# Last attention group: the first two probability blocks and the second half of V turned on the vector engine instead of the tensor engine

A Trainium2 kernel in raw Bass, reviewed for correctness before it was run.

## The reference

~~~python
import numpy as np
import jax
import jax.numpy as jnp
def _softmax(x, axis=-1):
    return jax.nn.softmax(x, axis=axis)
def _gelu(x):
    return jax.nn.gelu(x, approximate=True)
def _silu(x):
    return jax.nn.silu(x)
def _sigmoid(x):
    return jax.nn.sigmoid(x)
def _layernorm(x, axis=-1, eps=1e-05):
    m = jnp.mean(x, axis=axis, keepdims=True)
    v = jnp.var(x, axis=axis, keepdims=True)
    return (x - m) / jnp.sqrt(v + eps)
def _scatter_add(tgt, idx, src, axis=0):
    return tgt.at[idx].add(src)
def _segment_sum(src, seg, n):
    return jax.ops.segment_sum(src, seg, n)
kernel_name = 'mk_decoder_preln_d1_seqx_r8_2d640b'
def setup_inputs(seed: int=0):
    np.random.seed(seed)
    _w = jnp.asarray
    def _rec_inputs():
        import jax
        import jax.numpy as jnp
        _rk = jax.random.key(seed)
        x = 0.0001212 + 1 * jax.random.normal(jax.random.fold_in(_rk, 1), (8, 128, 512), jnp.float32)
        _lenS = 128 - jax.random.randint(jax.random.fold_in(_rk, 7), (8,), 0, max(1, 128 // 4) + 1, jnp.int32)
        _lenS2 = 128 - jax.random.randint(jax.random.fold_in(_rk, 8), (8,), 0, max(1, 128 // 4) + 1, jnp.int32)
        _ctx_4096P = jax.random.normal(jax.random.fold_in(_rk, 11), (8, 16, 512), jnp.float32)
        _ctx_4096c = jax.random.dirichlet(jax.random.fold_in(_rk, 511), 0.3 * jnp.ones((16,), jnp.float32), (8, 128))
        _ctx_4096t = jnp.einsum('bsk,bkd->bsd', _ctx_4096c, _ctx_4096P)
        _ctx_4096t = _ctx_4096t * jax.lax.rsqrt(jnp.mean(jnp.square(_ctx_4096t)) + 1e-12) * 0.953939
        ctx_4096 = -0.000125008 + 0.999885 * (_ctx_4096t + 0.3 * jax.random.normal(jax.random.fold_in(_rk, 611), (8, 128, 512), jnp.float32))
        return (x, ctx_4096)
    x, ctx_4096 = _rec_inputs()
    def _L0_attn_setup():
        import jax, jax.numpy as jnp
        import numpy as np
        NUM_HEADS = 32
        NUM_KV_HEADS = 8
        HEAD_DIM = 128
        key = jax.random.key(seed)
        ks = jax.random.split(key, 5)
        B, S, H = (2, 256, 512)
        Dq = NUM_HEADS * HEAD_DIM
        Dkv = NUM_KV_HEADS * HEAD_DIM
        return {'hidden_states': jax.random.normal(ks[0], (B, S, H), jnp.float32), 'w_q': jax.random.normal(ks[1], (H, Dq), jnp.float32) * 0.02, 'w_k': jax.random.normal(ks[2], (H, Dkv), jnp.float32) * 0.02, 'w_v': jax.random.normal(ks[3], (H, Dkv), jnp.float32) * 0.02, 'w_o': jax.random.normal(ks[4], (Dq, H), jnp.float32) * 0.02}
    _L0_attn_all = _L0_attn_setup()
    _L0_attn_in = {k: v for k, v in _L0_attn_all.items() if k in ('w_q', 'w_k', 'w_v', 'w_o')}
    del _L0_attn_all
    def _L0_xattn_setup():
        import jax, jax.numpy as jnp
        import numpy as np
        N, C, S = (16, 64, 512)
        rng = jax.random.key(seed)
        k1, k2, k3 = jax.random.split(rng, 3)
        return {'key': jax.random.normal(k1, (N, C, S), dtype=jnp.float32), 'value': jax.random.normal(k2, (N, C, S), dtype=jnp.float32), 'query': jax.random.normal(k3, (N, C, S), dtype=jnp.float32)}
    _L0_xattn_all = _L0_xattn_setup()
    _L0_xattn_in = {k: v for k, v in _L0_xattn_all.items() if k in ()}
    del _L0_xattn_all
    def _L0_ffn_setup():
        import jax, jax.numpy as jnp
        import numpy as np
        HIDDEN = 512
        INTER = 1376
        GROUPSIZE = 128
        PACK = 8
        def dequant_gptq(qweight, scales, zeros, groupsize):
            K = qweight.shape[0] * PACK
            N = qweight.shape[1]
            k = jnp.arange(K)
            q = qweight[k // PACK, :] >> (k % PACK * 4)[:, None] & 15
            n = jnp.arange(N)
            z = zeros[:, n // PACK] >> (n % PACK * 4)[None, :] & 15
            s = scales.astype(jnp.float32)
            zp = (z.astype(jnp.float32) + 1.0) * s
            g = k // groupsize
            return q.astype(jnp.float32) * s[g] - zp[g]
        key = jax.random.key(seed)
        ks = jax.random.split(key, 11)
        imax = 2147483647
        G_h = HIDDEN // GROUPSIZE
        G_i = (INTER + GROUPSIZE - 1) // GROUPSIZE
        x = (jax.random.normal(ks[0], (2, 256, HIDDEN), dtype=jnp.float32) * 0.5).astype(jnp.float16)
        return {'x': x, 'gate_qweight': jax.random.randint(ks[1], (HIDDEN // PACK, INTER), 0, imax, dtype=jnp.int32), 'gate_scales': (jax.random.uniform(ks[2], (G_h, INTER), dtype=jnp.float32) * 0.01 + 0.001).astype(jnp.float16), 'gate_zeros': jax.random.randint(ks[3], (G_h, INTER // PACK), 0, imax, dtype=jnp.int32), 'up_qweight': jax.random.randint(ks[4], (HIDDEN // PACK, INTER), 0, imax, dtype=jnp.int32), 'up_scales': (jax.random.uniform(ks[5], (G_h, INTER), dtype=jnp.float32) * 0.01 + 0.001).astype(jnp.float16), 'up_zeros': jax.random.randint(ks[6], (G_h, INTER // PACK), 0, imax, dtype=jnp.int32), 'down_qweight': jax.random.randint(ks[7], (INTER // PACK, HIDDEN), 0, imax, dtype=jnp.int32), 'down_scales': (jax.random.uniform(ks[8], (G_i, HIDDEN), dtype=jnp.float32) * 0.01 + 0.001).astype(jnp.float16), 'down_zeros': jax.random.randint(ks[9], (G_i, HIDDEN // PACK), 0, imax, dtype=jnp.int32)}
    _L0_ffn_all = _L0_ffn_setup()
    _L0_ffn_in = {k: v for k, v in _L0_ffn_all.items() if k in ('gate_qweight', 'gate_scales', 'gate_zeros', 'up_qweight', 'up_scales', 'up_zeros', 'down_qweight', 'down_scales', 'down_zeros')}
    del _L0_ffn_all
    return {'x': x, 'ctx_4096': ctx_4096, 'L0_attn_w_q': _L0_attn_in['w_q'], 'L0_attn_w_k': _L0_attn_in['w_k'], 'L0_attn_w_v': _L0_attn_in['w_v'], 'L0_attn_w_o': _L0_attn_in['w_o'], 'L0_ffn_gate_qweight': _L0_ffn_in['gate_qweight'], 'L0_ffn_gate_scales': _L0_ffn_in['gate_scales'], 'L0_ffn_gate_zeros': _L0_ffn_in['gate_zeros'], 'L0_ffn_up_qweight': _L0_ffn_in['up_qweight'], 'L0_ffn_up_scales': _L0_ffn_in['up_scales'], 'L0_ffn_up_zeros': _L0_ffn_in['up_zeros'], 'L0_ffn_down_qweight': _L0_ffn_in['down_qweight'], 'L0_ffn_down_scales': _L0_ffn_in['down_scales'], 'L0_ffn_down_zeros': _L0_ffn_in['down_zeros']}
def reference(x, ctx_4096, L0_attn_w_q, L0_attn_w_k, L0_attn_w_v, L0_attn_w_o, L0_ffn_gate_qweight, L0_ffn_gate_scales, L0_ffn_gate_zeros, L0_ffn_up_qweight, L0_ffn_up_scales, L0_ffn_up_zeros, L0_ffn_down_qweight, L0_ffn_down_scales, L0_ffn_down_zeros):
    import jax
    import jax.numpy as jnp
    def _L0_attn_ref(hidden_states, w_q, w_k, w_v, w_o):
        import jax, jax.numpy as jnp
        import numpy as np
        NUM_HEADS = 32
        NUM_KV_HEADS = 8
        HEAD_DIM = 128
        B, S, _ = hidden_states.shape
        Hq, Hkv, D = (NUM_HEADS, NUM_KV_HEADS, HEAD_DIM)
        g = Hq // Hkv
        scale = D ** (-0.5)
        q = (hidden_states @ w_q).reshape(B, S, Hkv, g, D)
        k = (hidden_states @ w_k).reshape(B, S, Hkv, D)
        v = (hidden_states @ w_v).reshape(B, S, Hkv, D)
        scores = jnp.einsum('bqhgd,bkhd->bhgqk', q, k) * scale
        causal = jnp.tril(jnp.ones((S, S), dtype=bool))
        scores = jnp.where(causal, scores, -jnp.inf)
        probs = jax.nn.softmax(scores.astype(jnp.float32), axis=-1).astype(q.dtype)
        attn = jnp.einsum('bhgqk,bkhd->bqhgd', probs, v)
        attn = attn.reshape(B, S, Hq * D)
        return attn @ w_o
    def _L0_xattn_ref(key, value, query):
        import jax, jax.numpy as jnp
        import numpy as np
        N, C, S = (16, 64, 512)
        KC = key.shape[1]
        sim = jnp.einsum('ncs,nds->ncd', key, query) * KC ** (-0.5)
        sim = jax.nn.softmax(sim, axis=1)
        context = jnp.einsum('ncd,nds->ncs', sim, value)
        return context
    def _L0_ffn_ref(x, gate_qweight, gate_scales, gate_zeros, up_qweight, up_scales, up_zeros, down_qweight, down_scales, down_zeros):
        import jax, jax.numpy as jnp
        import numpy as np
        HIDDEN = 512
        INTER = 1376
        GROUPSIZE = 128
        PACK = 8
        def dequant_gptq(qweight, scales, zeros, groupsize):
            K = qweight.shape[0] * PACK
            N = qweight.shape[1]
            k = jnp.arange(K)
            q = qweight[k // PACK, :] >> (k % PACK * 4)[:, None] & 15
            n = jnp.arange(N)
            z = zeros[:, n // PACK] >> (n % PACK * 4)[None, :] & 15
            s = scales.astype(jnp.float32)
            zp = (z.astype(jnp.float32) + 1.0) * s
            g = k // groupsize
            return q.astype(jnp.float32) * s[g] - zp[g]
        B, S, H = x.shape
        x2 = x.reshape(-1, H).astype(jnp.float32)
        Wg = dequant_gptq(gate_qweight, gate_scales, gate_zeros, GROUPSIZE)
        Wu = dequant_gptq(up_qweight, up_scales, up_zeros, GROUPSIZE)
        Wd = dequant_gptq(down_qweight, down_scales, down_zeros, GROUPSIZE)
        gate = x2 @ Wg
        up = x2 @ Wu
        inter = gate * jax.nn.sigmoid(gate) * up
        out = (inter @ Wd).astype(jnp.float16)
        return out.reshape(B, S, H)
    x = x + _L0_attn_ref(_layernorm(x, axis=-1), L0_attn_w_q, L0_attn_w_k, L0_attn_w_v, L0_attn_w_o)
    x = x + _L0_xattn_ref(ctx_4096, ctx_4096, _layernorm(x, axis=-1))
    x = x + _L0_ffn_ref(_layernorm(x, axis=-1), L0_ffn_gate_qweight, L0_ffn_gate_scales, L0_ffn_gate_zeros, L0_ffn_up_qweight, L0_ffn_up_scales, L0_ffn_up_zeros, L0_ffn_down_qweight, L0_ffn_down_scales, L0_ffn_down_zeros)
    return x
_drawn_inputs = setup_inputs
def setup_inputs(seed=0):
    import zlib
    import numpy as np
    out = dict(_drawn_inputs(seed))
    spreads = {}
    factors = {}
    for name, (base, spread) in spreads.items():
        noise = np.random.default_rng([zlib.crc32(name.encode()), seed]).standard_normal(out[name].shape)
        drawn = base * np.exp(spread * noise) if base else spread * noise
        out[name] = jnp.asarray(drawn.astype(out[name].dtype))
    for name, factor in factors.items():
        out[name] = (out[name] * factor).astype(out[name].dtype)
    return out
~~~

## The kernel before

This version passed the check below.

Parts that the change does not touch are left out, as marked.

~~~python
from contextlib import ExitStack
import numpy as np
import concourse.bass as bass
from concourse import mybir
ALU = mybir.AluOpType
ACT = mybir.ActivationFunctionType
AX_X = mybir.AxisListType.X
F32 = mybir.dt.float32
F32R = mybir.dt.float32r
F16 = mybir.dt.float16
I32 = mybir.dt.int32
I8 = mybir.dt.int8
P = 128
EPS = 1e-5
MASKED = -1e30
NIBBLES = 8
PRIME = 2
def decoder_kernel(nc, x, ctx_in, ctx_turned, w_q, w_k, w_v, w_o,
                   gate_q, gate_s, gate_z, up_q, up_s, up_z, down_q, down_s, down_z, out):
    NB, S, H = x.shape
    T = NB * S
    HC = H // P
    NG = w_k.shape[1] // P
    HG = w_q.shape[1] // w_k.shape[1]
    HALF = 512
    NH = T // HALF
    BH = HALF // S
    INTER = gate_q.shape[1]
    NT = (INTER + P - 1) // P
    SCALE = float(P) ** -0.5
    assert S == P and H == HALF and NH == 2 and HG == 4 and NG % 2 == 0
    HBLK = ["k", "v"] + [f"q{j}" for j in range(HG)]
    BLOCKS = [(u, 1) for u in HBLK] + [(u, 0) for u in HBLK]
    NBLK = len(BLOCKS)
    FILL = {0: [0], 1: [1, 2], 2: [3, 4], 3: [5], 4: [6], 5: [7], 6: [8], 7: [9], 8: [10], 10: [11]}
    TURN_V = {1: (1, 0, 4), 2: (1, 4, 9), 3: (1, 9, 13), 4: (1, 13, 16), 8: (0, 0, 4), 9: (0, 4, 10), 10: (0, 10, 16)}
    SPLIT_V = {5: 1, 11: 0}
    UNPACK = {0: 1, 9: 2, 10: 3}
    TURN, PV, OUT, ADD = 1, 2, 3, 4
    SLOTS = NB + OUT
    LAST_FILL = {0: [0, 1], 1: [2, 3], 2: [4], 3: [5]}
    LAST_TURN_V = 1
    LAST_SLOTS = NB + 1
    AT_NORM2, AT_SIM, AT_NORM3 = 3, 4, 6
    EARLY = 4
    STRIPS = 2 * HC + (NT + 1) // 2
    STEPS = 2
    STRIP_LOADS = 16 * 2
    QUAD = 32
    WORDS = 8
    assert STRIPS == 2 * (NG - 1) and 2 * H <= INTER and INTER % (2 * NIBBLES) == 0
    RING_GU, RING_D, RING_I, LAG = 4, 3, 3, 2
    SPLIT = {0: ["o0", "o1"], 1: ["o2", "o3"], 2: ["k"], 3: ["v"], 4: ["q0"], 5: ["q1"], 6: ["q2"], 7: ["q3"]}
    FIRST_UNITS = len(HBLK)
    UNITS = len(HBLK) + HG
    FIRST_DVE = (1, 3)
    WARM_FIRST, WARM_NEXT = 15, {0: 6, 3: 4}
    with ExitStack() as stack:
        def sem(name):
            return stack.enter_context(nc.semaphore(name))
        def allocator(scope):
            return lambda name, shape, dt=F32: scope.enter_context(nc.sbuf_tensor(name, shape, dt))
        sb = allocator(stack)
# ... lines 64 to 100 left out
        psum = stack.enter_context(nc.psum_tensor("psum", [P, 8, HALF], F32))
        BK_S, BK_T, BK_PV, BK_O, BK_VT, BK_PROJ = 0, 2, 4, 6, 1, (3, 5)
        BK_XT, BK_XS, BK_XC, BK_FT = BK_VT, 7, 3, 5
        zeros_gu = nc.dram_tensor("zeros_gu", [2, z_rows[0], WORDS * NIBBLES], I32)
        zeros_d = nc.dram_tensor("zeros_d", [z_rows[1], WORDS * NIBBLES], I32)
        unpacked_w = nc.dram_tensor("unpacked_w", [STRIPS, P, INTER], F32)
        with ExitStack() as scope:
# ... lines 108 to 124 left out
            vt = sb("vt", [P, 2, HALF])
            v_raw = sb("v_raw", [P, BH, P])
            v_hi = sb("v_hi", [P, NB, P], F32R)
            v_lo = sb("v_lo", [P, NB, P], F32R)
            probs = sb("probs", [P, 2, HG, P])
            pt = sb("pt", [P, HG, P])
            pt_hi = sb("pt_hi", [P, HG, P], F32R)
            pt_lo = sb("pt_lo", [P, HG, P], F32R)
            at_hi = sb("at_hi", [P, 2, HG, P], F32R)
            at_lo = sb("at_lo", [P, 2, HG, P], F32R)
# ... lines 135 to 235 left out
        FIRST_BLOCKS = len(HBLK)
        CTX_BLOCKS = NG * NBLK
        LAST = NG - 1
        ATT = NG * NB
        TILE_LOADS = 16 * 2
        GU = 2 * HC
        GU_AT = (0, 1, 2, 3, 5, 6, 8, 9)
        D_AT = (4, 10, 7, 11)
        ACT_AT = (0, 1, 4, 7)
        LAST_WINDOW = NT + LAG - 2
# ... lines 246 to 263 left out
        LATE = BH + 1
# ... lines 265 to 270 left out
        SUMS_BEFORE = 2 * (NT - LAG - 1)
        Y_POOL = (3, 6)
        FIRST_TURN = (BK_T, BK_VT, BK_PV, BK_O, BK_T, BK_VT, BK_T, BK_VT)
# ... lines 274 to 404 left out
        def _(pe):
            for s in (score_done, pt_done, pv_done, o_done):
                pe.sem_inc(s, PRIME)
            def passes(dst, a_hi, a_lo, b_hi, b_lo, start, stop):
                pe.matmul(dst, a_hi, b_hi, start=start, stop=False)
# ... lines 410 to 415 left out
            def project(unit, n, bank):
                hi, lo = weight(unit)
                cols = slice(n * HALF, (n + 1) * HALF)
                for c in range(HC):
                    mm = passes(psum[:, bank, :], hi[:, c, :], lo[:, c, :], xt_hi[:, c, cols],
# ... lines 421 to 437 left out
            def project_first(unit, bank):
                hi, lo = weight(unit)
                cols = slice(0, HALF)
                pe.wait_ge(w_hi, 1)
                pe.wait_ge(ln_hi[0], BH - 1)
# ... lines 443 to 467 left out
            def out_heads(g, u):
                step = g * NB
                pe.wait_ge(atlo_ready, step + u + 1 + PRIME)
                pe.wait_ge(w_lo, g * UNITS + FIRST_UNITS + HG)
                pe.wait_ge(o_added, step + u + PRIME - (g is not LAST))
                for j in range(HG):
                    mm = passes(psum[:, out_bank(g, u), :], at_hi[:, u % 2, j, :], at_lo[:, u % 2, j, :],
                                wo_hi[:, j, :], wo_lo[:, j, :], j == 0, j == HG - 1)
                mm.then_inc(o_done, 1)
            def cross_scores(b):
                if 0 <= b < NB:
                    pe.wait_ge(ln_hi[1], b + 1)
                    pe.wait_ge(ld_cxt, 16 * 2)
                    if b >= 1:
                        pe.wait_ge(xs_exp, b)
                    for c in range(HC):
                        mm = pe.matmul(psum[:, BK_XS, 0:P], query_t[:, b % 2, c, :],
                                       cxt[:, c, b * P:(b + 1) * P], start=(c == 0), stop=(c == HC - 1))
                    mm.then_inc(xs_done, 1)
            def turn_queries(b):
                if 0 <= b < NB:
                    pe.wait_ge(ln_ready[1], b + 1)
                    if b >= 1:
                        pe.wait_ge(ln_hi[1], b)
                    else:
                        pe.wait_ge(vt_lo, NG * NH)
                    turn_tile(BK_XT, xn[:, b % 2, :]).then_inc(ln_turned[1], 1)
            def cross_output(b):
                if 0 <= b < NB:
                    pe.wait_ge(xs_prob, b + 1)
                    pe.wait_ge(ld_cx, 16)
                    if b == 0:
                        pe.wait_ge(proj_out, CTX_BLOCKS)
                    else:
                        pe.wait_ge(x_added, b)
                    pe.matmul(psum[:, BK_XC, :], xprobs[:, b % 2, :], cx[:, b, :],
                              start=True, stop=True).then_inc(xc_done, 1)
            def turn_third(b):
                if 0 <= b < NB:
                    pe.wait_ge(ln_ready[2], b + 1)
                    if b >= LATE:
                        pe.wait_ge(ln_lo[2], b - 1)
                        pe.wait_ge(ln_hi[1], NB)
                    elif b >= 1:
                        pe.wait_ge(ln_lo[2], b)
                    else:
                        pe.wait_ge(proj_out, CTX_BLOCKS)
                    turn_tile(third_bank(b), xm[:, b % 2, :]).then_inc(ln_turned[2], 1)
            def scores(g, t):
                step, blocks = g * NB, g * NBLK + FIRST_BLOCKS
                pe.wait_ge(masked, step + t + PRIME)
                pe.wait_ge(proj_out, blocks + (0 if t < BH else len(HBLK)))
                for j in range(HG):
# ... lines 521 to 523 left out
                mm.then_inc(score_done, 1)
            def turn_values(g, n):
                pe.wait_ge(proj_out, g * NBLK + FIRST_BLOCKS + BLOCKS.index(("v", n)) + 1)
                pe.wait_ge(vt_lo, g * NH + (2 - n))
                turn_v(n)
            def fill(g, i):
# ... lines 530 to 535 left out
            def values(g, u):
                step = g * NB
                pe.wait_ge(ptlo_ready, step + u + 1 + PRIME)
                pe.wait_ge(vt_lo, g * NH + (1 if u < BH else 2))
                pe.wait_ge(atlo_ready, step + u + PRIME)
                passes(psum[:, BK_PV, :], v_hi[:, u, :], v_lo[:, u, :],
                       pt_hi[:].rearrange("p a b -> p (a b)"), pt_lo[:].rearrange("p a b -> p (a b)"),
                       True, True).then_inc(pv_done, 1)
            def group(g):
                for t in range(SLOTS):
                    if t < NB:
                        scores(g, t)
                    for i in FILL.get(t, ()):
                        fill(g, i)
                    if t == NB + 1:
                        out_heads(g, t - OUT)
                    if PV <= t < NB + PV:
                        values(g, t - PV)
                    if t >= OUT and t != NB + 1:
                        out_heads(g, t - OUT)
            def last_group():
                step = LAST * NB
                for t in range(LAST_SLOTS):
                    if t < NB:
                        scores(LAST, t)
                    if t >= 1:
                        u = t - 1
                        if u == 0:
                            pe.wait_ge(o_added, step + PRIME)
                        pe.wait_ge(prob_ready, step + u + 1)
                        pe.wait_ge(ptlo_ready, step + u + PRIME)
                        for j in range(HG):
                            mm = pe.transpose(psum[:, BK_T, j * P:(j + 1) * P], probs[:, u % 2, j, :], ident[:])
                        mm.then_inc(pt_done, 1)
                    if t == LAST_TURN_V:
                        turn_values(LAST, 1)
                    for i in LAST_FILL.get(t, ()):
                        fill(LAST, i)
                    cross_scores(t - AT_SIM)
                    if t >= EARLY:
                        out_heads(LAST, t - 2)
                    if t >= 1:
                        values(LAST, t - 1)
                    if 2 <= t < EARLY:
                        out_heads(LAST, t - 2)
                    turn_third(t - AT_NORM3)
                    turn_queries(t - AT_NORM2)
                    cross_output(t - AT_SIM)
            with pe.Fori(0, LAST) as g:
                group(g)
            last_group()
            def part_free(n, k):
                if (n, k) >= (0, HC):
                    done, count = copied(*part_ahead(n, k))
                    pe.wait_ge(done, count)
            def gate_up_half(n, c, m, k, h):
                w, r = width(n), n % RING_GU
                cols = slice(h * HALF, (h + 1) * HALF)
                dst = psum[0:w, 2 * (k % HC) + h, :]
                pe.matmul(dst, gw[:, r, m, c, 0:w], ft_hi[:, c, cols], start=True, stop=False)
                return pe.matmul(dst, gw[:, r, m, c, 0:w], ft_lo[:, c, cols], start=False, stop=True)
            def gate_up(n, c, m):
                k = gu_at(n, 2 * c + m)
                if c == 0 and m == 0:
                    pe.wait_ge(ld_gu[n % RING_GU], (n // RING_GU + 1) * TILE_LOADS)
                part_free(n, k)
                for h in range(NH):
                    mm = gate_up_half(n, c, m, k, h)
                mm.then_inc(part_done, 1)
# ... lines 605 to 609 left out
            def down_half(c, j, h, bank):
                w, r, i = width(c), c % RING_D, c % RING_I
                cols = slice(h * HALF, (h + 1) * HALF)
                weights = dw[0:w, r, j * P:(j + 1) * P]
                pe.matmul(psum[:, bank, :], weights, int_hi[0:w, i, cols], start=True, stop=False)
                return pe.matmul(psum[:, bank, :], weights, int_lo[0:w, i, cols], start=False, stop=True)
            def down(c, j):
# ... lines 617 to 620 left out
                part_free(c + LAG, k)
                for h in range(NH):
                    mm = down_half(c, j, h, 2 * (k % HC) + h)
                mm.then_inc(part_done, 1)
# ... lines 625 to 633 left out
            pe.wait_ge(ln_lo[2], BH)
            pe.wait_ge(o_added, ATT + PRIME)
            pe.wait_ge(ld_gu[0], TILE_LOADS)
            first_half(0, 0)
# ... lines 638 to 688 left out
        def _(act):
            def split_first(unit):
                act.copy(weight(unit)[0], weight(unit, raw=True)).then_inc(w_hi, 1)
            def tile_first(b, k, hi, bank):
                act.wait_ge(ln_turned[k], b + 1)
                act.copy(hi[:, :, b * P:(b + 1) * P],
                         psum[:, bank, :].rearrange("p (c t) -> p c t", c=HC)).then_inc(ln_hi[k], 1)
            def project_out(unit, n, bank):
# ... lines 697 to 700 left out
                else:
                    act.copy(dst, psum[:, bank, :]).then_inc(proj_out, 1)
            def v_first(n):
                act.copy(v_hi[:, n * BH:(n + 1) * BH, :],
                         psum[:, BK_VT, :].rearrange("p (a b) -> p a b", a=BH)).then_inc(vt_hi, 1)
            def first_unit(i):
                act.wait_ge(ld_w[HBLK[i][0]], 16)
# ... lines 708 to 767 left out
            def exponentials(g, t):
# ... lines 769 to 773 left out
                e.then_inc(exp_done, 1)
            def values_first(g, n):
                act.wait_ge(vt_done, 3 - n)
                act.wait_ge(pv_done, g * NB + (0 if n == 1 else BH) + PRIME)
                v_first(n)
            def values_rounded(g, n):
                act.wait_ge(v_turned, g * NH + (2 - n))
                act.wait_ge(pv_done, g * NB + (0 if n == 1 else BH) + PRIME)
                act.copy(v_hi[:, n * BH:(n + 1) * BH, :], v_raw[:]).then_inc(vt_hi, 1)
            def fill_out(g, i):
                unit, n = BLOCKS[i]
                act.wait_ge(proj_done, g * NBLK + FIRST_BLOCKS + i + 1)
                if unit == "v":
                    act.wait_ge(vt_done, 1)
                    act.wait_ge(v_turned, g * NH)
                else:
                    act.wait_ge(score_done, g * NB + (0 if n == 1 else BH) + PRIME)
                project_out(unit, n, BK_PROJ[i % 2])
            def heads_first(g, u):
                act.wait_ge(pv_done, g * NB + u + 1 + PRIME)
                act.wait_ge(o_done, g * NB + u - 1 + PRIME)
                act.copy(at_hi[:, u % 2], psum[:, BK_PV, :].rearrange("p (a b) -> p a b", a=HG)
                         ).then_inc(athi_ready, 1)
            def split_out(g, unit):
                if unit == "o0":
                    act.wait_ge(ld_w["o"], g * 16 + 16)
                    act.wait_ge(o_done, g * NB + PRIME)
                split_first(unit)
            def split_next(g, unit):
# ... lines 803 to 805 left out
            def group(g):
                step = g * NB
                for t in range(SLOTS + 1):
                    if t in SPLIT_V:
                        values_rounded(g, SPLIT_V[t])
                    if t < NB:
                        exponentials(g, t)
                    for i in FILL.get(t, ()):
                        fill_out(g, i)
                    if PV <= t < NB + PV:
                        heads_first(g, t - PV)
                    if TURN <= t < NB + TURN:
                        u = t - TURN
                        act.wait_ge(pt_turned, step + u + 1)
                        act.wait_ge(pv_done, step + u + PRIME)
                        act.copy(pt_hi[:], pt[:]).then_inc(pthi_ready, 1)
                    for unit in SPLIT.get(t, ()):
                        if unit[0] == "o":
                            split_out(g, unit)
                        else:
                            split_next(g, unit)
            def last_group():
                step = LAST * NB
                for t in range(LAST_SLOTS):
                    if t >= 1:
                        u = t - 1
                        act.wait_ge(pt_done, u + 1 + PRIME)
                        act.wait_ge(pv_done, step + u + PRIME)
                        act.copy(pt_hi[:], psum[:, BK_T, :].rearrange("p (a b) -> p a b", a=HG)
                                 ).then_inc(pthi_ready, 1)
                    third_norm(t - AT_NORM3)
                    if t < NB:
                        exponentials(LAST, t)
                    if t == LAST_TURN_V:
                        values_first(LAST, 1)
                    for i in LAST_FILL.get(t, ()):
                        fill_out(LAST, i)
                    if t >= EARLY:
                        cross_exp(t - AT_SIM)
                        second_norm(t - AT_NORM2)
                    if t >= 1:
                        heads_first(LAST, t - 1)
                    if t < EARLY:
                        second_norm(t - AT_NORM2)
                    third(t - AT_NORM3)
                    queries_out(t - AT_NORM2)
                    for unit in SPLIT.get(t, ()):
                        if unit[0] == "o":
                            split_out(LAST, unit)
            with act.Fori(0, LAST) as g:
                group(g)
            last_group()
            def first_first(m, h):
                cols = slice(h * HALF, (h + 1) * HALF)
                act.wait_ge(part_done, h * GU + m + 1)
                act.mul((f_g, f_u)[m][:, 0, cols], psum[:, 2 * m + h, :], gu_s[:, m, 0, 0:1]).then_inc(act_out, 1)
# ... lines 862 to 887 left out
            def inner_first(n):
                w = width(n)
                act.wait_ge(int_ready, n + 1)
                if n >= RING_I:
                    act.wait_ge(part_done, part_count(n - RING_I + LAG, length(n - RING_I + LAG) - 1))
                act.copy(int_hi[0:w, n % RING_I], f_u[0:w, n % 2]).then_inc(inthi_ready, 1)
            def down_part(c, j):
                k = d_at(c, j)
                act.wait_ge(part_done, part_count(c + LAG, k))
                if c == NT - LAG - 1 and j == HC - 1:
                    act.wait_ge(o_summed, SUMS_BEFORE)
                elif c >= 2:
                    act.wait_ge(o_summed, 2 * (c - 2) + j // 2 + 1)
                act.mul(o_sum[:, j] if c == 0 else o_part[:, j // 2], part(P, k),
                        d_s[:, j, c:c + 1]).then_inc(act_out, 1)
            for n in range(NT + LAG - 1):
# ... lines 904 to 916 left out
                if n < NT:
# ... lines 918 to 920 left out
                    act.activation(f_g[0:w, n % 2], f_g[0:w, n % 2], ACT.Silu).then_inc(silu_ready, 1)
            for h in range(NH):
                act.wait_ge(last_done, h * HC + 1)
                act.wait_ge(o_summed, SUMS_BEFORE + 1)
                act.mul(o_part[:, 1, h * HALF:(h + 1) * HALF], psum[:, h * HC, :],
                        d_s[:, 0, NT - 1:NT]).then_inc(last_part, 1)
            act.wait_ge(last_done, NH * HC)
            act.wait_ge(o_summed, SUMS_BEFORE + 2)
            act.mul(o_part[:, 0, HALF:T], psum[:, NH * HC - 1, :], d_s[:, HC - 1, NT - 1:NT]).then_inc(last_part, 1)
            for i, b in enumerate(Y_POOL):
                act.wait_ge(y_turned, b + 1)
                act.copy(y_part[:, i], psum[:, b, :].bitcast(F16)[:, 0:H]).then_inc(y_copied, 1)
        @block.gpsimd
        def _(pool):
# ... lines 935 to 973 left out
            def first_pow(b):
                pool.wait_ge(first_eps, b + 1)
                pool.tensor_tensor(rstd[:, b:b + 1], vareps[:, b:b + 1], halfneg[:], ALU.pow).then_inc(first_power, 1)
            def split_second(unit, count):
                hi, lo = weight(unit)
                pool.wait_ge(w_hi, count)
                pool.tensor_tensor(lo, weight(unit, raw=True), hi.bitcast(F32), ALU.subtract).then_inc(w_lo, 1)
            first_deviation(0)
            for b in range(1, BH):
                first_pow(b)
            pool.wait_ge(first_dve, BH // 2)
            split_second(HBLK[0], 1)
            split_second(HBLK[1], 2)
            for i in range(BH):
                first_pow(BH + i)
                split_second(HBLK[2 + i], 3 + i)
            def normalise(g, t):
                pool.wait_ge(inv_ready, g * NB + t + 1)
                pool.tensor_tensor(probs[:, t % 2], probs[:, t % 2],
                                   rowinv[:, t % 2, :].unsqueeze(2).to_broadcast([P, HG, P]),
                                   ALU.mult).then_inc(prob_ready, 1)
            def group(g):
                n = 0
                for t in range(SLOTS + 1):
                    if t in SPLIT_V:
                        half = slice(SPLIT_V[t] * BH, (SPLIT_V[t] + 1) * BH)
                        pool.wait_ge(vt_hi, g * NH + (3 - SPLIT_V[t]))
                        pool.tensor_tensor(v_lo[:, half, :], v_raw[:], v_hi[:, half, :].bitcast(F32),
                                           ALU.subtract).then_inc(vt_lo, 1)
                    if t < NB:
                        normalise(g, t)
                    if TURN <= t < NB + TURN:
                        pool.wait_ge(pthi_ready, g * NB + t - TURN + 1)
                        pool.tensor_tensor(pt_lo[:], pt[:], pt_hi[:].bitcast(F32), ALU.subtract).then_inc(ptlo_ready, 1)
                    for unit in SPLIT.get(t, ()):
                        n += 1
                        split_second(unit, g * UNITS + FIRST_UNITS + n)
            def last_group():
                n = 0
                for t in range(LAST_SLOTS):
                    if t < NB:
                        normalise(LAST, t)
                    for unit in SPLIT.get(t, ()):
                        if unit[0] == "o":
                            n += 1
                            split_second(unit, LAST * UNITS + FIRST_UNITS + n)
                    cross(t)
            def cross(t):
                b = t - AT_NORM3 + 1
                if 0 <= b < NB:
                    inverse_deviation(b, 2)
                b = t - AT_NORM2 + 1
                if 0 <= b < NB:
                    inverse_deviation(b, 1)
            with pool.Fori(0, LAST) as g:
                group(g)
            last_group()
            inverse_deviation(7, 1)
            for b in range(4, NB):
                inverse_deviation(b, 2)
            def inner(n):
                w = width(n)
# ... lines 1036 to 1039 left out
            def inner_second(n):
                w = width(n)
                pool.wait_ge(inthi_ready, n + 1)
                pool.tensor_tensor(int_lo[0:w, n % RING_I], f_u[0:w, n % 2], int_hi[0:w, n % RING_I].bitcast(F32),
                                   ALU.subtract).then_inc(intlo_ready, 1)
            def down_sum(c, j):
                done, count = copied(c + LAG, d_at(c, j))
                pool.wait_ge(done, count)
                if j % 2:
                    done, count = copied(c + LAG - 1, d_at(c - 1, j))
                    pool.wait_ge(done, count)
                elif c >= 2:
                    pool.wait_ge(o_summed, 2 * (c - 2) + j // 2 + 1)
                pool.tensor_tensor(o_sum[:, j], o_part[:, j // 2], o_sum[:, j], ALU.add).then_inc(o_summed, 1)
# ... lines 1054 to 1064 left out
            down_sum(NT - LAG, 0)
            for h in range(NH):
                cols = slice(h * HALF, (h + 1) * HALF)
                pool.wait_ge(last_part, h + 1)
                pool.wait_ge(o_summed, SUMS_BEFORE + 2)
                pool.tensor_tensor(o16[:, 0, cols], o_part[:, 1, cols], o_sum[:, 0, cols],
                                   ALU.add).then_inc(last_pool, 1)
            pool.wait_ge(last_part, NH + 1)
            done, count = copied(LAST_WINDOW, HC - 1)
            pool.wait_ge(done, count)
# ... lines 1075 to 1080 left out
        def _(dve):
            for s in (masked, ptlo_ready, atlo_ready, o_added):
                dve.sem_inc(s, PRIME)
            steps = [0]
            def after(ins):
# ... lines 1086 to 1091 left out
            def tile_second(b, k, hi, lo, bank):
                if k == 0 and b == BH - 1:
                    dve.wait_ge(first_hi, 1)
                else:
                    dve.wait_ge(ln_hi[k], b if k == 0 and b >= BH else b + 1)
                cols = slice(b * P, (b + 1) * P)
                dve.tensor_tensor(lo[:, :, cols], psum[:, bank, :].rearrange("p (c t) -> p c t", c=HC),
                                  hi[:, :, cols].bitcast(F32), ALU.subtract).then_inc(ln_lo[k], 1)
            squares = {}
            def first_count(b):
                r = slice(b, b + 1)
                dve.wait_ge(ld_x[b], 16)
                after(dve.bn_stats(stats[:, b, :], xacc[:, b, :]))
# ... lines 1105 to 1123 left out
            def first_norm(b):
                dve.wait_ge(first_rstd, b)
                dve.tensor_scalar(first_xn(b), xacc[:, b, :], meanvar[:, b, 0:1], rstd[:, b:b + 1],
                                  ALU.subtract, ALU.mult).then_inc(first_dve, 1)
            def first_second(b):
                tile_second(b, 0, xt_hi, xt_lo, FIRST_TURN[b])
# ... lines 1130 to 1176 left out
            def v_second(n):
                dve.tensor_tensor(v_lo[:, n * BH:(n + 1) * BH, :],
                                  psum[:, BK_VT, :].rearrange("p (a b) -> p a b", a=BH),
                                  v_hi[:, n * BH:(n + 1) * BH, :].bitcast(F32),
                                  ALU.subtract).then_inc(vt_lo, 1)
            dve.wait_ge(vt_hi, 1)
            v_second(0)
            def cross_max(b):
# ... lines 1185 to 1199 left out
            def add_heads(g, u):
                dve.wait_ge(o_done, g * NB + u + 1 + PRIME)
                dve.tensor_tensor(xacc[:, u, :], psum[:, out_bank(g, u), :], xacc[:, u, :],
                                  ALU.add).then_inc(o_added, 1)
            def turn_probs(g, t):
                dve.wait_ge(prob_ready, g * NB + t + 1)
                dve.wait_ge(ptlo_ready, g * NB + t + PRIME)
                for i in range(P // QUAD):
                    for j in range(i + 1):
                        queries, keys = slice(i * QUAD, (i + 1) * QUAD), slice(j * QUAD, (j + 1) * QUAD)
                        turned = dve.transpose(pt[keys, :, queries], probs[queries, t % 2, :, keys])
                turned.then_inc(pt_turned, 1)
            def turn_values(g, n, first, last):
                if first == 0:
                    dve.wait_ge(proj_out, g * NBLK + FIRST_BLOCKS + BLOCKS.index(("v", n)) + 1)
                    dve.wait_ge(vt_lo, g * NH + (2 - n))
                for k in range(first, last):
                    i, j = divmod(k, P // QUAD)
                    heads, keys = slice(i * QUAD, (i + 1) * QUAD), slice(j * QUAD, (j + 1) * QUAD)
                    turned = dve.transpose(v_raw[keys, :, heads],
                                           vt[heads, n, :].rearrange("p (a b) -> p a b", a=BH)[:, :, keys])
                if last == (P // QUAD) ** 2:
                    turned.then_inc(v_turned, 1)
            def unpack_step(g, i):
# ... lines 1224 to 1229 left out
                else:
                    dve.wait_ge(unpacked, g * (2 * STEPS) + i)
                    dve.wait_ge(ld_zn, g * (2 * STRIP_LOADS) + (r + 1) * STRIP_LOADS)
                    dve.scalar_tensor_tensor(q.bitcast(F32R), q, -1.0, u_zn[:], ALU.add, ALU.subtract).then_inc(unpacked, 1)
            def cross_add(b):
                if 0 <= b < NB:
# ... lines 1236 to 1242 left out
            def heads_count(g, u):
                dve.wait_ge(o_added, g * NB + u + 1 + PRIME)
                count(u, 1)
            def scales():
# ... lines 1247 to 1250 left out
            def mask(g, t):
                step, r = g * NB, t % 2
                dve.wait_ge(score_done, step + t + 1 + PRIME)
                dve.tensor_tensor(probs[:, r], psum[:, BK_S, :].rearrange("p (a b) -> p a b", a=HG),
                                  causal[:].unsqueeze(1).to_broadcast([P, HG, P]),
                                  ALU.add).then_inc(masked, 1)
                dve.wait_ge(masked, step + t + 1 + PRIME)
                dve.tensor_reduce(negmax[:, r, :], probs[:, r], AX_X, ALU.max,
                                  negate=True).then_inc(neg_ready, 1)
# ... lines 1260 to 1262 left out
            def heads_second(g, u):
                dve.wait_ge(athi_ready, g * NB + u + 1)
                dve.tensor_tensor(at_lo[:, u % 2], psum[:, BK_PV, :].rearrange("p (a b) -> p a b", a=HG),
                                  at_hi[:, u % 2].bitcast(F32), ALU.subtract).then_inc(atlo_ready, 1)
            def values_second(g, n):
                dve.wait_ge(vt_hi, g * NH + (3 - n))
                v_second(n)
            def group(g):
                for t in range(SLOTS + 1):
                    if t >= ADD:
                        add_heads(g, t - ADD)
                    if t < NB:
                        if t >= 2:
                            dve.wait_ge(pt_turned, g * NB + t - 1)
                        mask(g, t)
                    if TURN <= t < NB + TURN:
                        turn_probs(g, t - TURN)
                    if t == 0:
                        unpack_step(g, 0)
                    if t < NB:
                        inverse(g, t)
                    if PV <= t < NB + 1:
                        heads_second(g, t - PV)
                    if t == NB + PV:
                        heads_second(g, NB - 1)
                    if t in UNPACK:
                        unpack_step(g, UNPACK[t])
                    if t in TURN_V:
                        turn_values(g, *TURN_V[t])
            def last_group():
                step = LAST * NB
                for t in range(LAST_SLOTS):
                    if t < NB:
                        dve.wait_ge(pt_done, t - 1 + PRIME)
                        mask(LAST, t)
                    if t >= 1:
                        u = t - 1
                        dve.wait_ge(pthi_ready, step + u + 1)
                        dve.tensor_tensor(pt_lo[:], psum[:, BK_T, :].rearrange("p (a b) -> p a b", a=HG),
                                          pt_hi[:].bitcast(F32), ALU.subtract).then_inc(ptlo_ready, 1)
                    cross_max(t - AT_SIM)
                    if 3 <= t < EARLY:
                        add_heads(LAST, t - 3)
                    if t < NB:
                        inverse(LAST, t)
                    cross_inverse(t - AT_SIM)
                    if t > AT_SIM:
                        cross_add(t - AT_SIM - 1)
                        cross_count(t - AT_SIM - 1)
                    if t == EARLY - 1:
                        heads_count(LAST, t - 3)
                    if t >= EARLY:
                        add_heads(LAST, t - 2)
                        if t < NB:
                            heads_count(LAST, t - 2)
                    if t == LAST_TURN_V:
                        values_second(LAST, 1)
                    if t >= 1:
                        heads_second(LAST, t - 1)
                    if t == EARLY:
                        scales()
                    if t == EARLY - 1:
                        add_heads(LAST, t - 2)
                        heads_count(LAST, t - 2)
                    if t == NB:
                        heads_count(LAST, t - 2)
                    third_second(t - AT_NORM3)
            dve.memset(pt[:], 0.0).then_inc(consts_dve, 1)
            dve.wait_ge(consts_dve, 2)
            with dve.Fori(0, LAST) as g:
                group(g)
            last_group()
            def first_add(c, m, h):
                k = 2 * c + m
                cols = slice(h * HALF, (h + 1) * HALF)
                dst = (f_g, f_u)[m][:, 0, cols]
                dve.wait_ge(part_done, h * GU + k + 1)
                done, count = copied(0, h * GU + k - 2)
# ... lines 1341 to 1412 left out
            dve.tensor_tensor(int_lo[0:w, n % RING_I], f_u[0:w, n % 2], int_hi[0:w, n % RING_I].bitcast(F32),
                              ALU.subtract).then_inc(intlo_ready, 1)
            for j in range(1, HC):
                down_add(NT - LAG, j)
# ... lines 1417 to 1438 left out
_INS = ["x", "ctx_4096", "ctx_turned", "L0_attn_w_q", "L0_attn_w_k", "L0_attn_w_v", "L0_attn_w_o",
# ... lines 1440 to 1442 left out
def kernel(**inputs):
# ... lines 1444 to 1447 left out
    for name in _INS:
# ... lines 1449 to 1457 left out
        args.append(nc.dram_tensor(f"in_{name}", a.shape, mybir.dt.from_np(a.dtype), kind="ExternalInput").ap())
    shape = inputs["x"].shape
    args.append(nc.dram_tensor("out_0", shape, F32, kind="ExternalOutput").ap())
# ... lines 1461 to 1464 left out
~~~

## The change

In the last group the tensor engine is the busy engine, so the change moves some of its transposes to the vector engine. Probability blocks 0 and 1 and half 1 of V are turned by 32x32 vector transposes through `pt` and `v_raw`, with the scalar engine rounding and gpsimd forming the low parts, as the looped groups already do. Blocks 2 to 7 keep the tensor-engine path through PSUM. Semaphore thresholds are shifted to match, and `out_heads(LAST, 0)` moves ahead of `values(LAST, 1)` to fill the wait.

~~~diff
--- before.py
+++ after.py
@@ -38,9 +38,11 @@
     UNPACK = {0: 1, 9: 2, 10: 3}
     TURN, PV, OUT, ADD = 1, 2, 3, 4
     SLOTS = NB + OUT
     LAST_FILL = {0: [0, 1], 1: [2, 3], 2: [4], 3: [5]}
-    LAST_TURN_V = 1
+    LAST_BLOCKS = 2
+    LAST_TURN_V = {0: (0, 4), 1: (4, 8), 2: (8, 16)}
+    LAST_SPLIT_V = 3
     LAST_SLOTS = NB + 1
     AT_NORM2, AT_SIM, AT_NORM3 = 3, 4, 6
     EARLY = 4
     STRIPS = 2 * HC + (NT + 1) // 2
@@ -489,9 +491,9 @@
                     pe.wait_ge(ln_ready[1], b + 1)
                     if b >= 1:
                         pe.wait_ge(ln_hi[1], b)
                     else:
-                        pe.wait_ge(vt_lo, NG * NH)
+                        pe.wait_ge(vt_lo, NG * NH - 1)
                     turn_tile(BK_XT, xn[:, b % 2, :]).then_inc(ln_turned[1], 1)
             def cross_output(b):
                 if 0 <= b < NB:
                     pe.wait_ge(xs_prob, b + 1)
@@ -557,27 +559,25 @@
                 step = LAST * NB
                 for t in range(LAST_SLOTS):
                     if t < NB:
                         scores(LAST, t)
-                    if t >= 1:
+                    if t > LAST_BLOCKS:
                         u = t - 1
-                        if u == 0:
+                        if u == LAST_BLOCKS:
                             pe.wait_ge(o_added, step + PRIME)
                         pe.wait_ge(prob_ready, step + u + 1)
                         pe.wait_ge(ptlo_ready, step + u + PRIME)
                         for j in range(HG):
                             mm = pe.transpose(psum[:, BK_T, j * P:(j + 1) * P], probs[:, u % 2, j, :], ident[:])
                         mm.then_inc(pt_done, 1)
-                    if t == LAST_TURN_V:
-                        turn_values(LAST, 1)
                     for i in LAST_FILL.get(t, ()):
                         fill(LAST, i)
                     cross_scores(t - AT_SIM)
-                    if t >= EARLY:
+                    if t >= EARLY or t == 2:
                         out_heads(LAST, t - 2)
                     if t >= 1:
                         values(LAST, t - 1)
-                    if 2 <= t < EARLY:
+                    if 2 < t < EARLY:
                         out_heads(LAST, t - 2)
                     turn_third(t - AT_NORM3)
                     turn_queries(t - AT_NORM2)
                     cross_output(t - AT_SIM)
@@ -828,17 +828,20 @@
                 step = LAST * NB
                 for t in range(LAST_SLOTS):
                     if t >= 1:
                         u = t - 1
-                        act.wait_ge(pt_done, u + 1 + PRIME)
+                        if u < LAST_BLOCKS:
+                            act.wait_ge(pt_turned, step + u + 1)
+                        else:
+                            act.wait_ge(pt_done, u - LAST_BLOCKS + 1 + PRIME)
                         act.wait_ge(pv_done, step + u + PRIME)
-                        act.copy(pt_hi[:], psum[:, BK_T, :].rearrange("p (a b) -> p a b", a=HG)
-                                 ).then_inc(pthi_ready, 1)
+                        act.copy(pt_hi[:], pt[:] if u < LAST_BLOCKS else
+                                 psum[:, BK_T, :].rearrange("p (a b) -> p a b", a=HG)).then_inc(pthi_ready, 1)
+                    if t == LAST_SPLIT_V:
+                        values_rounded(LAST, 1)
                     third_norm(t - AT_NORM3)
                     if t < NB:
                         exponentials(LAST, t)
-                    if t == LAST_TURN_V:
-                        values_first(LAST, 1)
                     for i in LAST_FILL.get(t, ()):
                         fill_out(LAST, i)
                     if t >= EARLY:
                         cross_exp(t - AT_SIM)
@@ -991,27 +994,35 @@
                 pool.wait_ge(inv_ready, g * NB + t + 1)
                 pool.tensor_tensor(probs[:, t % 2], probs[:, t % 2],
                                    rowinv[:, t % 2, :].unsqueeze(2).to_broadcast([P, HG, P]),
                                    ALU.mult).then_inc(prob_ready, 1)
+            def values_second(g, n):
+                half = slice(n * BH, (n + 1) * BH)
+                pool.wait_ge(vt_hi, g * NH + (3 - n))
+                pool.tensor_tensor(v_lo[:, half, :], v_raw[:], v_hi[:, half, :].bitcast(F32),
+                                   ALU.subtract).then_inc(vt_lo, 1)
+            def probs_second(g, u):
+                pool.wait_ge(pthi_ready, g * NB + u + 1)
+                pool.tensor_tensor(pt_lo[:], pt[:], pt_hi[:].bitcast(F32), ALU.subtract).then_inc(ptlo_ready, 1)
             def group(g):
                 n = 0
                 for t in range(SLOTS + 1):
                     if t in SPLIT_V:
-                        half = slice(SPLIT_V[t] * BH, (SPLIT_V[t] + 1) * BH)
-                        pool.wait_ge(vt_hi, g * NH + (3 - SPLIT_V[t]))
-                        pool.tensor_tensor(v_lo[:, half, :], v_raw[:], v_hi[:, half, :].bitcast(F32),
-                                           ALU.subtract).then_inc(vt_lo, 1)
+                        values_second(g, SPLIT_V[t])
                     if t < NB:
                         normalise(g, t)
                     if TURN <= t < NB + TURN:
-                        pool.wait_ge(pthi_ready, g * NB + t - TURN + 1)
-                        pool.tensor_tensor(pt_lo[:], pt[:], pt_hi[:].bitcast(F32), ALU.subtract).then_inc(ptlo_ready, 1)
+                        probs_second(g, t - TURN)
                     for unit in SPLIT.get(t, ()):
                         n += 1
                         split_second(unit, g * UNITS + FIRST_UNITS + n)
             def last_group():
                 n = 0
                 for t in range(LAST_SLOTS):
+                    if 1 <= t <= LAST_BLOCKS:
+                        probs_second(LAST, t - 1)
+                    if t == LAST_SPLIT_V:
+                        values_second(LAST, 1)
                     if t < NB:
                         normalise(LAST, t)
                     for unit in SPLIT.get(t, ()):
                         if unit[0] == "o":
@@ -1292,11 +1303,16 @@
             def last_group():
                 step = LAST * NB
                 for t in range(LAST_SLOTS):
                     if t < NB:
-                        dve.wait_ge(pt_done, t - 1 + PRIME)
+                        if 2 <= t < LAST_BLOCKS + 2:
+                            dve.wait_ge(pt_turned, step + t - 1)
+                        elif t >= LAST_BLOCKS + 2:
+                            dve.wait_ge(pt_done, t - 1 - LAST_BLOCKS + PRIME)
                         mask(LAST, t)
-                    if t >= 1:
+                    if t in LAST_TURN_V:
+                        turn_values(LAST, 1, *LAST_TURN_V[t])
+                    if t > LAST_BLOCKS:
                         u = t - 1
                         dve.wait_ge(pthi_ready, step + u + 1)
                         dve.tensor_tensor(pt_lo[:], psum[:, BK_T, :].rearrange("p (a b) -> p a b", a=HG),
                                           pt_hi[:].bitcast(F32), ALU.subtract).then_inc(ptlo_ready, 1)
@@ -1314,10 +1330,10 @@
                     if t >= EARLY:
                         add_heads(LAST, t - 2)
                         if t < NB:
                             heads_count(LAST, t - 2)
-                    if t == LAST_TURN_V:
-                        values_second(LAST, 1)
+                    if t < LAST_BLOCKS:
+                        turn_probs(LAST, t)
                     if t >= 1:
                         heads_second(LAST, t - 1)
                     if t == EARLY:
                         scales()
~~~

## The check

The check is the build for the chip, then a run in the instruction-level simulator with its race detector on. The run must end, and the outputs must be finite and agree with the reference within bounds. The ways it can end:

A. it passes
B. a data race: two accesses to the same memory (SBUF, PSUM or DRAM) that nothing orders, a PSUM bank conflict among them
C. a semaphore race: a wait that different increments can meet, or an increment or clear that is not ordered with a wait and can change what the wait sees
D. deadlock or hang: instructions wait on each other for ever, whether the build finds the cycle, the simulator stops, or the run times out
E. NaN or inf turns up in an output or on the way
F. wrong values: finite, but they differ from the reference by more than the check allows
G. a read of memory that was never written or still holds another tile's data, or an access out of bounds
H. the build refuses the kernel: no space, an operand or instruction that the hardware rules do not allow, or a check of the builder such as low-precision accumulation
I. the chip stops the program with an error

## The review, before the run

Numbers used: NB=8, NG=8, NH=2, BH=4, LAST=7, step=56, PRIME=2.

**`pt`, `pt_hi`, `pt_lo`, blocks 0 and 1.**
- `turn_probs(LAST, t)` waits for `ptlo_ready` at 58+t, so gpsimd has finished with the old `pt`. Gpsimd had itself waited for the scalar copy.
- The scalar engine waits for `pt_turned` at 57+u and `pv_done` at 58+u before it overwrites `pt_hi`.
- `probs_second` waits for `pthi_ready` at 57+u.
- The blocks of `pt` that `turn_probs` does not write stay zero from the memset, as in the loop.

**Handover to PSUM at block 2.**
- The tensor engine waits for `ptlo_ready` at 60, which is gpsimd's second increment. The vector engine's first `ptlo_ready` increment comes after `pt_done` and then `pthi_ready`, so the two incrementers are ordered.
- Bank `BK_T` is first written behind `o_added` at 58. `out_heads(LAST, 0)` at t=2 waits for the same count.

**`pt_done`.** It now rises only for u=2..7, from 2 to 8. The scalar wait `u - LAST_BLOCKS + 1 + PRIME` runs from 3 to 8. The vector wait at t=4..7 runs from 3 to 6, and each value means block t-2 has been read.

**`probs` reuse.** At t=2 and 3, `pt_turned` at 57 and 58 means blocks 0 and 1 were read. The dropped waits at t=0 and 1 were met by the priming alone.

**V half 1.**
- `vt_lo` and `vt_hi` enter the last group at 15 and `v_turned` at 14.
- `turn_values` waits for `proj_out` at 92 (block ("v",1)) and `vt_lo` at 15, so `v_raw` is free.
- The pieces (0,4), (4,8), (8,16) cover all 16 blocks, and the last raises `v_turned` to 15. `values_rounded` waits for 15 and for `pv_done` at 58.
- Gpsimd waits for `vt_hi` at 16 and raises `vt_lo` to 16. `values(LAST, 4)` at t=5 needs that 16.
- `vt_done` now stays at 1. The visible `fill_out` needs only 1, and `values_first` is no longer called.

**Bank 1.** `turn_queries(0)` now waits for `vt_lo` at 15. No tensor transpose of V uses `BK_VT` in this group, so its earlier readers are long done. If the bank served as an output bank in the loop, the earlier `o_added` wait covers it.

**Deadlock trace.**
- t=0: the vector engine waits for fills 0 and 1. These need only scores, exponentials and weights already split.
- t=1: `pt_turned`(0) leads to `pt_hi`, gpsimd `pt_lo`, `values(0)`, `heads_first(0)` and `heads_second(0)`. Block 1's `normalise` follows `probs_second(0)` on gpsimd and needs only `inverse(1)`.
- t=2: `out_heads(0)` needs `heads_second(0)` and the o3 split, both issued in t=1. `values(1)` needs `probs_second(1)`, which does not depend on `out_heads(0)`.
- t=2 to 3: gpsimd blocks in `inverse_deviation(0, 1)` until `heads_count(0)` at vector t=3. That needs `prob_ready` for block 2, posted before the block, and `exp(3)`. The scalar engine reaches `exp(3)` after `values_rounded`, whose counts were posted at t=2. No cycle appears.

**Numerics and operands.** The split arithmetic and the operand shapes are those of the looped groups.

**Least trust.** `pt` and `v_raw` used to be dead after group 6 and now live to about t=3 of the last group. SBUF is tight, and later-phase buffers probably reuse scoped space. Those allocations and the load gates are not shown. A buffer over `v_raw` or `pt` gated only on an early count would race. A hidden wait for `vt_done` at 2 or `pt_done` at 10 would hang. Both tensors sit among `vt`, `v_hi`, `probs` and `pt_hi`, which were already live in this group, so such an overlay is unlikely.

Chances: A 72%, B 11%, C 3%, D 7%, E 1%, F 3%, G 1%, H 1%, I 1%.

Forecast: A.

## The result

The version passed the check.

## An earlier try

An earlier version of this change deadlocked:

~~~text
DeadlockException: Deadlock detected!
simulate(): machine quiescent with 38 timeline(s) still parked — deadlock:
  core 0 I-1104: parked on DeviceAcquire { device: Engine { engine: PE, component: WAIT_STAGE }, role: OTHER, parts: DeviceParts { mask: 65535, mode: 0 } }
  core 0 I-1104: parked on SemWait { wait: SyncWait { sync_type: semaphore, id: 153, ant_name: Some("vt_lo"), wait_mode: sem_ge_imm, wait_value: Some(16), wait_reg: None }, receive_overhead_ns: 29 }
  core 0 I-1105: parked on DeviceAcquire { device: Engine { engine: PE, component: WAIT_STAGE }, role: OTHER, parts: DeviceParts { mask: 65535, mode: 0 } }
  core 0 I-1106: parked on DeviceAcquire { device: Engine { engine: PE, component: WAIT_STAGE }, role: OTHER, parts: DeviceParts { mask: 65535, mode: 0 } }
  core 0 I-1107: parked on DeviceAcquire { device: Engine { engine: PE, component: WAIT_STAGE }, role: OTHER, parts: DeviceParts { mask: 65535, mode: 0 } }
  core 0 I-1109: parked on DeviceAcquire { device: Engine { engine: PE, component: WAIT_STAGE }, role: OTHER, parts: DeviceParts { mask: 65535, mode: 0 } }
[cut]
~~~

From that version to this one:

~~~diff
--- before.py
+++ after.py
@@ -34,20 +34,20 @@
     NBLK = len(BLOCKS)
     FILL = {0: [0], 1: [1, 2], 2: [3, 4], 3: [5], 4: [6], 5: [7], 6: [8], 7: [9], 8: [10], 10: [11]}
     TURN_V = {1: (1, 0, 4), 2: (1, 4, 9), 3: (1, 9, 13), 4: (1, 13, 16), 8: (0, 0, 4), 9: (0, 4, 10), 10: (0, 10, 16)}
     SPLIT_V = {5: 1, 11: 0}
     UNPACK = {0: 1, 9: 2, 10: 3}
     TURN, PV, OUT, ADD = 1, 2, 3, 4
     SLOTS = NB + OUT
     LAST_FILL = {0: [0, 1], 1: [2, 3], 2: [4], 3: [5]}
     LAST_BLOCKS = 2
-    LAST_TURN_V = {1: (0, 5), 2: (5, 10), 3: (10, 16)}
-    LAST_SPLIT_V = 4
+    LAST_TURN_V = {0: (0, 4), 1: (4, 8), 2: (8, 16)}
+    LAST_SPLIT_V = 3
     LAST_SLOTS = NB + 1
     AT_NORM2, AT_SIM, AT_NORM3 = 3, 4, 6
     EARLY = 4
     STRIPS = 2 * HC + (NT + 1) // 2
     STEPS = 2
     STRIP_LOADS = 16 * 2
     QUAD = 32
     WORDS = 8
     assert STRIPS == 2 * (NG - 1) and 2 * H <= INTER and INTER % (2 * NIBBLES) == 0
@@ -486,19 +486,19 @@
                         mm = pe.matmul(psum[:, BK_XS, 0:P], query_t[:, b % 2, c, :],
                                        cxt[:, c, b * P:(b + 1) * P], start=(c == 0), stop=(c == HC - 1))
                     mm.then_inc(xs_done, 1)
             def turn_queries(b):
                 if 0 <= b < NB:
                     pe.wait_ge(ln_ready[1], b + 1)
                     if b >= 1:
                         pe.wait_ge(ln_hi[1], b)
                     else:
-                        pe.wait_ge(vt_lo, NG * NH)
+                        pe.wait_ge(vt_lo, NG * NH - 1)
                     turn_tile(BK_XT, xn[:, b % 2, :]).then_inc(ln_turned[1], 1)
             def cross_output(b):
                 if 0 <= b < NB:
                     pe.wait_ge(xs_prob, b + 1)
                     pe.wait_ge(ld_cx, 16)
                     if b == 0:
                         pe.wait_ge(proj_out, CTX_BLOCKS)
                     else:
                         pe.wait_ge(x_added, b)
~~~

## Which parts matter

Each of these was run through the same check:

- the change without its part at lines 575 to 835 (from `if t >= EARLY:`) of the kernel before: deadlocked ("DeadlockException: Deadlock detected! / simulate(): machine quiescent with 18 timeline(s) still parked — deadlock: /   core 0 I-1009: parked on SemWait { wait: SyncWait { sync_type: semaphore, id: 163, ant_name: Some("ptlo_ready"), wait_mode: sem_ge_imm, wait_value: Some(59), wait_reg: None }, receive_overhead_ns: 12 }")
- the change without its part at lines 999 to 1007 (from `half = slice(SPLIT_V[t] * BH, (SPLIT_V[t] + 1) * BH)`) of the kernel before: passed the check

## Why

**The earlier try.** Its tensor engine parked on `vt_lo` at 16. The first printed tensor-engine wait for 16 in that version's last group was `pe.wait_ge(vt_lo, NG * NH)` in `turn_queries(0)`, the next-to-last call of t=3. The 16th count came from gpsimd's V split at t=4, behind the scalar engine's `values_rounded` at t=4.

In scalar code order that call follows the `pt_hi` copy for u=3, which waits for `pt_done` at 3-2+1+2 = 4. Count 4 is the tensor engine's transpose at its own t=4, later in code than `turn_queries(0)`. That closes a cycle.

This version breaks it twice.
- With `LAST_SPLIT_V = 3`, the copy ahead of `values_rounded` waits for `pt_done` at 3. Those transposes precede `turn_queries(0)` in t=3.
- The wait becomes `NG * NH - 1` = 15, the value on entry: one increment before the loop plus 14 in it. `values(LAST, 0)` at t=1 already waited for 15.

Whether either edit alone would do is not run. The printed lines show no cycle in either case.

**The source of `pt_hi`.** Tensor transposes now start at t=3, so `pt_done` is still 2 at t=1. The run without lines 575 to 835 put back the scalar wait `u + 1 + PRIME` = 3 at t=1. The tensor engine's `values(LAST, 0)` at t=1 waits for `ptlo_ready` at 59, which is behind gpsimd's `probs_second`, behind that copy. The copy waits for a transpose at tensor t=3, after `values(LAST, 0)`.

The report names 59 but no engine. `turn_probs(LAST, 1)` has the same count, though `inverse(LAST, 1)` stands before it. That part also holds the `out_heads` reorder, and the added `values_rounded` lines adjoin it in the diff and may have gone with it, so the run undoes several edits at once and does not show whether the reorder is needed.

**Two incrementers of `ptlo_ready`.** Gpsimd takes it to 59 and 60, and the vector engine raises it from u=2 on. The vector's first increment waits for `pthi_ready` at 59, behind `pt_done` at 3, behind the tensor engine's `ptlo_ready` at 60. The chain keeps them in order.

**Reuse.**
- `pt`: `turn_probs` waits for `ptlo_ready` at 58+t, so the previous block has been read.
- `probs`: at t=2 and 3 the mask waits for `pt_turned` at 57 and 58. From t=4 it waits for `pt_done` at t-1, which stands for block t-2.
- `v_raw`: `turn_values` waits for `vt_lo` at 15, so gpsimd has finished with half 0.
- `v_hi`: `values_rounded` waits for `pv_done` at 58, the end of group 6. `values(LAST, 4)` needs `vt_lo` at 16.

**Placement of `turn_values`.** On the vector engine it follows `mask(LAST, 0)`. Its `proj_out` count of 92 comes from `fill_out`, which follows `exponentials(LAST, 0)`, which depends on that mask. Placed before the mask it would have closed a cycle (not run).

**The refactor.** Without lines 999 to 1007 the check still passes: those helpers only name code that the loop already held inline.

**Not settled.** The `vt_lo` wait in `turn_queries(0)` no longer stands for a read of bank 1 in the last group. The definition of `out_bank` is left out, so whether bank 1 has another user there, and what would order it, cannot be read here; the race detector raised nothing.

## On a chip

No chip run is shown, and neither is any gain in time. The Trainium skill's page on PSUM says that two engines in one bank and quadrant at the same time raise an error on the chip, so the freer use of bank 1 rests on ordering in lines left out and on the simulator's race detector.

## The review in hindsight

The forecast was right. The deciding steps were the counts at the handover from `pt` to PSUM: `pt_done` rising "only for u=2..7, from 2 to 8" with the scalar wait at "from 3 to 8", and the proof that the two incrementers of `ptlo_ready` are ordered. The run without lines 575 to 835, which put the scalar wait back to its old count among other edits, deadlocked with a wait on `ptlo_ready` at 59.

There is one real gap. For t=3 the review says the scalar engine reaches `exp(3)` "after `values_rounded`, whose counts were posted at t=2". It skips the wait standing just before `values_rounded`, the `pt_hi` copy's `pt_done` at 3, which is posted only at tensor t=3. With the split one step later, the same copy's wait, there for 4, closed the earlier try's cycle together with the old `vt_lo` count of 16.

It also treated the new `vt_lo` wait of 15 purely as a question about bank 1. It did not note that the old count would have made the tensor engine wait on the V split, nor that `values(LAST, 0)` already makes 15 redundant.

## What to carry to other kernels

When work moves between engines, trace each new wait together with every wait that stands before its producer on the producer's own engine; here a split placed one step later sat behind a transpose that came after the waiter. When a semaphore loses its first increments, recompute every threshold on it: in the run without lines 575 to 835, one put back at the old count closes a cycle. When an old wait also guarded a buffer that has a new source, check what it now orders and whether its count forces a needless dependence.
